# A change to a kernel

A Trainium2 kernel in raw Bass. Each change is traced through the code before it is run; then its result is given, and at the end why.

## The inputs

From the reference program:

~~~python
kernel_name = 'mk_lm_tower_d1_tok_ids768_r4_43e9fb'
~~~

The reference program's inputs, by name, type and shape:

~~~text
x: int32 [64, 128]
L0_tok_weight: float32 [50257, 192]
L0_attn_gate1: float32 []
L0_attn_in_proj_w: float32 [1030, 192]
L0_attn_conv_w: float32 [640, 4]
L0_attn_conv_b: float32 [640]
L0_attn_dt_bias: float32 [6]
L0_attn_A_log: float32 [6]
L0_attn_D: float32 [6]
L0_attn_norm_w: float32 [384]
L0_attn_out_proj_w: float32 [192, 384]
L0_ffn_Wsc: float32 [192, 4]
L0_ffn_bsc: float32 [4]
L0_ffn_W1c: float32 [4, 192, 768]
L0_ffn_b1c: float32 [4, 768]
L0_ffn_W2c: float32 [4, 768, 192]
L0_ffn_b2c: float32 [4, 192]
L0_ffn_Wsu: float32 [192, 4]
L0_ffn_bsu: float32 [4]
L0_ffn_W1u: float32 [4, 192, 768]
L0_ffn_b1u: float32 [4, 768]
L0_ffn_W2u: float32 [4, 768, 192]
L0_ffn_b2u: float32 [4, 192]
~~~

## The kernel

This version passes the check below. Parts that the changes do not touch are left out, as marked.

~~~python
from contextlib import ExitStack
import concourse.bass as bass
from concourse import mybir
F32 = mybir.dt.float32
I32 = mybir.dt.int32
BF16 = mybir.dt.bfloat16
ALU = mybir.AluOpType
ACT = mybir.ActivationFunctionType
AX = mybir.AxisListType
ds = bass.ds
P = 128
SEQS, L = 64, 128
NT = SEQS * L
D = 192
DB = D - P
GS = 4
NG = SEQS // GS
# ... lines 18 to 23 left out
F = 768
FC = F // P
FH = F // 2
NE = 4
CAP = NT // NE
LIST = NT
NLIST = NE * LIST + 2 * P
LINE = 16
DUMMY = NT
UT = 2
# ... lines 34 to 50 stand in the diff
LAST_SSD = NG + 1
KNOWN = 5
KNOWN_ROWS = GL * (2 * KNOWN - 1)
SW = 32
MAGIC = 12582912.0
QMAX, QEPS, LNEPS = 127.0, 1e-8, 1e-5
NO_SLOT = 40000.0
HPB = HEADS // 2
# ... lines 59 to 65 stand in the diff
def wait_apart(eng, sem, value, marks):
    if not (isinstance(value, int) and value <= 0):
        eng.wait_ge(sem, value)
        if not isinstance(value, int):
            eng.sem_inc(marks, 1)
class Chain:
    def __init__(self, eng, sem, turn, steps):
        self.eng, self.sem, self.base, self.steps, self.n = eng, sem, turn * steps, steps, 0
    def __call__(self, ins, marks=None):
        self.n += 1
        ins.then_inc(self.sem, 1)
        if marks is None:
# ... lines 78 to 83 stand in the diff
    if g is None or (g % 2 == 1 and g < NG - 1):
        return None
    return (g + 1) // 2, max(g - 1, 0) if g % 2 == 0 else g
def listed_turn(t):
    g = t - 5 if t <= LAST_SSD else t - 4
# ... lines 89 to 91 left out
def listed(p, n):
    groups = [1] + [2] * (NG // 2 - 1) + [1]
    return 16 * GS * sum(groups[p:n:2])
# ... lines 95 to 98 left out
def pipeline(body, turns=LAST_SSD + 1):
    for t in range(turns):
        body(t, *groups(t))
def build(nc, A, out):
    with ExitStack() as ctx:
        def sb(name, shape, dt=F32, c=ctx):
            return c.enter_context(nc.sbuf_tensor(name, shape, dt))
        def sem(name):
# ... lines 107 to 109 left out
        hr_dram = nc.dram_tensor("hr_dram", [NT + P, 2 * D], F32, kind="Internal").ap()
# ... lines 111 to 132 left out
        turn_of = [sb(f"turn_of{m}", [1, 2, 2 * TT[m] + 2], I32) for m in range(2)]
# ... lines 134 to 165 left out
        hx = sb("hx", [P, 4, GS, D], c=a)
# ... lines 167 to 178 left out
        hr = sb("hr", [P, 2, GS, 2 * D], c=a)
# ... lines 180 to 188 left out
        ids, ids_s = sb("ids", [P, 2, UT, LINE], I32), sb("ids_s", [P, 2, UT, LINE], I32)
        xg = sb("xg", [P, 2, UT, 2 * D])
        w1a_t, w1b_t = sb("w1a_t", [P, 2, F]), sb("w1b_t", [P, 2, FH])
        fx_a, fx_b = sb("fx_a", [P, TL]), sb("fx_b", [P, TL])
        ht = sb("ht", [P, 2, FC, TL])
        osb, res = sb("osb", [P, 2, UT, D]), sb("res", [P, 2, UT, D])
        og = sb("og", [P, 2, UT, D])
# ... lines 196 to 201 stand in the diff
        NC = NE * SEQS + NE
        cnt_a, cnt_b, ones_b, lt_b = (sb(n, [P, w], BF16) for n, w in (("cnt_a", NC), ("cnt_b", NC), ("ones_b", P), ("lt_b", P)))
        w1a_u = sb("w1a_u", [P, NE * F])
        w1b_u = sb("w1b_u", [P, NE * FH])
        w2s_u = sb("w2s_u", [P, NE * FC * D])
        b1s_u, b2s_u = sb("b1s_u", [P, NE * FC]), sb("b2s_u", [P, NE * D])
        tp, mm0, mm1, sg0, sg1, cx, yb, misc = (bank(n) for n in ("tp", "mm0", "mm1", "sg0", "sg1", "cx", "yb", "misc"))
# ... lines 209 to 211 left out
        hid, outp = ((mm0, mm1), (sg0, sg1)), (cx, yb)
        PFC, OUTC = 0, 128
        s_ids, s_wa, s_wc, s_wu, s_fill = sem("token_ids"), sem("weights_a"), sem("weights_c"), sem("weights_u"), sem("lists_filled")
        s_clear = sem("fill_values")
        s_const, s_prep, s_pe_, s_sig = sem("constants"), sem("prepared"), sem("exp_a_log"), sem("exp_gate")
        s_idx, s_q, s_rd = sem("gather_index"), sem("quant_scale"), sem("rounded")
        s_gath = [sem(f"gathered{p}") for p in range(2)]
        s_vr = sem("var1_s")
        s_ve, s_rstd, s_rs1, s_xn, s_hx = sem("stats1"), sem("rstd1_s"), sem("norm1_s"), sem("xn_s"), sem("hx_s")
        s_tr1, s_xt = sem("transposed1"), sem("xt_s")
        s_mm, s_ci, s_cv, s_xbc, s_z = sem("projected"), sem("conv_started"), sem("conv_done"), sem("xbc_s"), sem("z_s")
        s_zc = sem("z_copied")
        s_nr2 = sem("norm2_s")
        s_dab, s_u, s_dt = sem("dt_abs"), sem("dt_exp"), sem("dt_s")
        s_side, s_sdc, s_sdt = sem("side_products"), sem("side_copied"), sem("side_transposed")
        s_ct, s_rows, s_sg, s_e, s_cx, s_xd, s_m, s_yp, s_yd, s_y2 = (sem(n) for n in (
            "step_sums", "step_sum_rows", "seg_sums", "decays", "cb_and_x", "xd_s", "mixed", "y_product", "y_read", "y_gated"))
        s_sq, s_sd, s_rs, s_o, s_h1, s_ve2, s_rstd2, s_xn2 = (sem(n) for n in (
            "y_squared", "side_values", "rms", "out_product", "h1_s", "stats2", "rstd2_s", "xn2_s"))
        s_d, s_el, s_oh, s_pf, s_dest = (sem(n) for n in (
            "logits", "router_exp", "one_hot", "prefixes", "dest_s"))
        s_st = [sem(f"stored{p}") for p in range(2)]
        s_sc = [sem(f"listed{p}") for p in range(2)]
        c_pool = sem("pool_chain")
        ch = {n: sem(f"chain_{n}") for n in STEPS}
        s_cmp, s_cnt, s_tab, s_slot = sem("compared"), sem("counted"), sem("tiles_listed"), sem("slots_found")
        s_su = [sem(f"listed_u{p}") for p in range(2)]
        s_dts, s_free = sem("dt_values"), sem("stage_a_done")
        s_early = sem("early_units_listed")
        marks_dve, marks_pe, marks_pool, marks_act, marks_sp = (
            sem(f"marks_{n}") for n in ("dve", "pe", "pool", "act", "sp"))
        c_setup, c_find = sem("chain_setup"), sem("chain_lists")
        block = ctx.enter_context(nc.Block())
        hr_by_seq = hr_dram[0:NT, :].rearrange("(b l) c -> l b c", l=L)
        s_mean, s_wot, s_wots, s_fused, s_wy = (sem(n) for n in (
            "route_means", "w_out_transposed", "w_out_turned", "route_fused", "route_weights"))
        s_xw, s_lg = sem("route_from_x"), sem("route_values")
        n_wa = 16 * 21
        n_w = 16 * (2 + 4 * NE)
        f_w, f_t, f_x, f_m1, f_ge, f_m2, f_r, f_o = (sem(n) for n in (
            "unit_weights", "unit_transposed", "unit_x", "unit_hidden_product", "unit_gelu", "tile_out_product",
            "unit_rest", "tile_out"))
        f_id, f_is, f_g, f_og, f_s = ([sem(f"{n}{v}") for v in range(2)] for n in (
# ... lines 255 to 257 left out
        def turn(m, i, turn_, body):
            for v in range(2):
                body(m, i, v, turn_)
        def turns(eng, m, start, before, body):
            n = turn_count(eng, m)
            with eng.Fori(start, TT[m]) as i:
                with eng.If(i < n):
                    turn(m, i, i if m == 0 else i + before, body)
            return n
        def unit_back(m, i, v, before, lag):
            if lag == 1 and v == 1:
                return m, i, 0
            if m == 1 and isinstance(i, int) and i == 0:
                m, i = 0, before
            return m, i - 1, (v - lag) % 2
        def load_biases(eng, to, names, done):
            for dst_, name in zip(to, names):
                eng.dma_start(dst_[:, :], A[name]).then_inc(done, 16)
        def load_expert(eng, e, to, names, done):
            w1a_, w1b_, w2_ = to
            w1, w2 = (A[n] for n in names)
            eng.dma_start(w1a_[:, ds(e * F, F)], w1[ds(e, 1), 0:P, :].rearrange("e p f -> p (e f)")).then_inc(done, 16)
            for n in range(2):
                eng.dma_start(w1b_[n * DB:(n + 1) * DB, ds(e * FH, FH)],
                              w1[ds(e, 1), P:D, n * FH:(n + 1) * FH].rearrange("e p f -> p (e f)")).then_inc(done, 16)
            eng.dma_start(w2_[:, ds(e * FC * D, FC * D)].rearrange("p (c n) -> p c n", c=FC),
                          w2[ds(e, 1), :, :].rearrange("e (c p) n -> p (e c) n", p=P)).then_inc(done, 16)
        def experts_sp(sp, store):
            def lists_ready(m):
# ... lines 287 to 291 left out
                else:
                    for p in range(2):
                        sp.wait_ge(s_su[p], 16 * (LIST_V[p] * LIST_T + (1 - p) * (SEQS - sum(LIST_V) * LIST_T)))
            def load_ids(to, m, i, v, done):
                row = sp.value_load(turn_of[m][0:1, 0, ds(2 * i + v, 1)], min_val=0, max_val=NLIST - TL)
                rows = (list_c, list_u)[m][ds(row, TL), :].rearrange("(p t) o -> p t o", t=UT)
                sp.dma_start(to[:, v, :, :], rows).then_inc(done, 16)
            before = [0]
            def body(m, i, v, turn_):
                wait_apart(sp, f_g[v], 16 * UT * turn_, marks_sp)
                load_ids(ids, m, i, v, f_id[v])
                if not (isinstance(turn_, int) and turn_ < 1):
                    wait_apart(sp, f_s[v], 16 * UT * (turn_ - 1), marks_sp)
                    bm, bi, bv = unit_back(m, i, v, before[0], 2)
# ... lines 306 to 323 left out
            for v in range(2):
                wait_apart(sp, f_s[v], 16 * UT * (before[0] + n - 1), marks_sp)
# ... lines 326 to 366 left out
        def _(pool):
            chain = [0]
            def link(ins):
                chain[0] += 1
                ins.then_inc(c_pool, 1)
                pool.wait_ge(c_pool, chain[0])
# ... lines 373 to 413 left out
            def body(t, g1, g2, g3, g4, g5):
# ... lines 415 to 438 left out
                def route_y():
                    if g4 is None:
                        return
                    to = lgt[:, (g4 + 1) % RING, :, :]
# ... lines 443 to 446 left out
                def route():
                    if g4 is None:
                        return
                    to = lgt[:, (g4 + 1) % RING, :, :]
# ... lines 451 to 463 left out
                def list_tokens(part=None):
# ... lines 465 to 467 left out
                    b, first = of
# ... lines 469 to 472 left out
                    for j in range(n) if part is None else range(part * n // 2, (part + 1) * n // 2):
                        nc.gpsimd.indirect_dma_start(
                            out=list_c[:, :], out_offset=bass.IndirectOffsetOnAxis(ap=desti[:, p, j:j + 1], axis=0),
                            in_=tok[:, GS * first + j, :], in_offset=None).then_inc(s_sc[p], 16)
# ... lines 477 to 499 left out
                route_x()
                route_y()
                gate_y(2)
                norm2()
                list_tokens(1)
# ... lines 505 to 517 stand in the diff
                wait_apart(pool, f_id[v], 16 * (turn_ + 1), marks_pool)
                if m == 0 or isinstance(i, int):
                    wait_apart(pool, f_r, unit - 1, marks_pool)
                wait_apart(pool, f_t, unit - 1, marks_pool)
                rows = hr_dram[0:KNOWN_ROWS, :] if isinstance(unit, int) and unit < EARLY else hr_dram[:, :]
                for t in range(UT):
# ... lines 524 to 526 left out
            def gather_out(v, turn_):
                wait_apart(pool, f_is[v], 16 * (turn_ + 1), marks_pool)
                wait_apart(pool, f_r, 2 * turn_ + v - 1, marks_pool)
                for t in range(UT):
# ... lines 531 to 534 left out
            def scatter_unit(v, turn_):
                wait_apart(pool, f_is[v], 16 * (turn_ + 1), marks_pool)
                for t in range(UT):
                    wait_apart(pool, f_o, UT * (2 * turn_ + v) + t + 1, marks_pool)
                    nc.gpsimd.indirect_dma_start(
                        out=out_rows, out_offset=bass.IndirectOffsetOnAxis(ap=ids_s[:, v, t, 0:1], axis=0),
                        in_=osb[:, v, t, :], in_offset=None, bounds_check=NT - 1, oob_is_err=False).then_inc(f_s[v], 16)
            def common_landed():
                for v in range(2):
                    wait_apart(pool, f_s[v], 16 * UT * before[0], marks_pool)
            def unit_body(m, i, v, turn_):
                gather_unit(m, i, v, turn_)
                back = turn_ - 2 + v
                if not (isinstance(back, int) and back < 0):
# ... lines 549 to 555 stand in the diff
            nc.gpsimd.memset(zrow[:, :], 0.0)
            norm1(0)
            nc.gpsimd.memset(fill[:, :], DUMMY).then_inc(s_clear, 1)
            pool.wait_ge(s_clear, 1)
            pipeline(body)
            rms, route_y, norm2, list_tokens = body(NG + 2, *groups(NG + 2))
            rms()
            route_y()
            unit_body(0, 1, 0, 1)
# ... lines 565 to 569 left out
            unit_body(0, 2, 0, 2)
            list_tokens()
            unit_body(0, 2, 1, 2)
            turn(0, 3, 3, unit_body)
            for p in range(2):
                wait_apart(pool, s_st[p], CREDIT + 16 * (NG // 2), marks_pool)
            with pool.Fori(4, LISTING) as i:
# ... lines 577 to 583 stand in the diff
            before[0] = turns(pool, 0, LISTING + LIST_T, 0, unit_body)
            pool.wait_ge(s_tab, 2)
            turn(1, 0, before[0], unit_body)
            n1 = turn_count(pool, 1)
            with pool.Fori(1, TT[1]) as i:
# ... lines 589 to 603 left out
            for v in range(2):
                wait_apart(pool, f_s[v], 16 * UT * n, marks_pool)
        @block.scalar
        def _(act):
# ... lines 608 to 616 left out
            def body(t, g1, g2, g3, g4, g5):
# ... lines 618 to 714 left out
                def exp_logits():
                    if batch(g5) is None:
                        return
                    b, first = batch(g5)
# ... lines 719 to 759 left out
            def copy_x(unit):
                act.wait_ge(f_t, unit + 1)
# ... lines 762 to 771 left out
            def gelus(m, i, v, unit):
                b1_ = (b1s, b1s_u)[m]
                e = act.value_load(turn_of[m][0:1, 1, ds(2 * i + v, 1)], min_val=0, max_val=NE - 1)
                for step, chunks in enumerate(((0, 1, 3, 4), (2, 5))):
                    wait_apart(act, f_m1, 2 * unit + step + 1, marks_act)
# ... lines 777 to 780 left out
                    last.then_inc(f_ge, 1)
            def unit_body(m, i, v, turn_):
                unit = 2 * turn_ + v
                if not (isinstance(unit, int) and unit < 1):
                    gelus(*unit_back(m, i, v, before[0], 1), unit - 1)
                copy_x(unit)
# ... lines 787 to 820 left out
        def _(pe):
            mmul = nc.tensor.matmul
# ... lines 823 to 825 left out
            mmul(misc[:, 0:2 * NE], ones[0:DB, :], wr_b[:, :], start=False, stop=True).then_inc(s_mean, 1)
# ... lines 827 to 832 left out
            for c in range(ZT):
                to = misc[:, OUTC + 2 * NE * c:OUTC + 2 * NE * (c + 1)]
# ... lines 835 to 837 left out
            def transpose_x(v, turn_):
                pe.wait_ge(f_g[v], 16 * UT * (turn_ + 1))
# ... lines 840 to 843 left out
            def body(t, g1, g2, g3, g4, g5):
# ... lines 845 to 856 left out
                def step_sums():
# ... lines 858 to 861 left out
                    mmul(sg1[:, HPB * P:(HPB + 1) * P], drep[:, :], le[:, :], start=True, stop=True).then_inc(s_ct, 1)
# ... lines 863 to 898 left out
                def side_back():
# ... lines 900 to 908 left out
                    nc.tensor.transpose(misc[:, 0:P], side_s[:, :], ident[:, :]).then_inc(s_sdt, 1)
                def project(m):
# ... lines 911 to 925 left out
                    if m % 2 == 1:
                        for n in range(2):
                            r, c0 = slice(n * DB, (n + 1) * DB), column(m - 1 + n)
                            mmul(tile_bank(g2, m - 1 + n)[:, :], win_b[r, c0:c0 + P], xt_b[r, p, :], start=False, stop=True).then_inc(s_mm, 1)
# ... lines 930 to 941 left out
                def to_tp(half):
                    if g1 is None:
                        return
                    rows, c0 = (P, DB)[half], half * P
# ... lines 946 to 956 left out
                def prefixes():
# ... lines 958 to 960 left out
                    b, first = of
# ... lines 962 to 1019 left out
                project(6)
                cbx(3)
                out_product(1)
                to_tp(1)
                step_sums()
                project(7)
# ... lines 1026 to 1048 stand in the diff
                    wait(pe, f_o, UT * (unit - 1) + t + 1)
# ... lines 1050 to 1081 stand in the diff
            pe.wait_ge(s_early, 1)
            pe.wait_ge(s_zc, ZT * NG)
            pe.wait_ge(s_e, GS * NG)
            hidden_product(0, 0, 0, nothing)
            side, side_back, out_product, prefixes = body(NG + 2, *groups(NG + 2))
            side()
            pe.wait_ge(s_sdc, NG + 2)
            transpose_x(1, 0)
            side_back()
            out_product(0)
            hidden_product(0, 1, 1, nothing)
# ... lines 1093 to 1121 stand in the diff
            ts, tt, stt = v.tensor_scalar, v.tensor_tensor, v.scalar_tensor_tensor
            n_setup = [0]
            def link(ins):
                n_setup[0] += 1
                ins.then_inc(c_setup, 1)
                dve.wait_ge(c_setup, n_setup[0])
# ... lines 1128 to 1135 left out
            def norm_stats(x, st, mv, minus, var, link):
                link(row_stats(x, st, mv, link))
                ts(var, mv[:, :, 1], LNEPS, None, ALU.add)
                return ts(minus, mv[:, :, 0], -1.0, None, ALU.mult)
            def quantise(g):
                p, link = g % 2, Chain(dve, ch["quant"], g, STEPS["quant"])
                dve.wait_ge(s_gath[p], 64 * (g // 2 + 1))
                link(v.tensor_reduce(q1[:, 0, :], gath[:, p, :, :], AX.X, ALU.max, apply_absolute_value=True))
                wait(dve, s_rs1, g)
                link(ts(q1[:, 1, :], q1[:, 0, :], 1.0 / QMAX, QEPS, ALU.mult, ALU.max))
                wait(dve, s_rd, g)
                v.reciprocal(q1[:, 2, :], q1[:, 1, :]).then_inc(s_q, 1)
                link.end()
            def clip(g):
                p, link = g % 2, Chain(dve, ch["clip"], g, STEPS["clip"])
# ... lines 1151 to 1163 left out
            ts(nega[:, :], nega[:, :], -1.0, None, ALU.mult).then_inc(s_prep, 1)
# ... lines 1165 to 1171 left out
            v.tensor_copy(ysq[0:DB, 1, 0:ZT * P], cx[0:DB, 0:ZT * P]).then_inc(s_wots, 1)
            v.memset(wy[:, :, :], 0.0)
            def body(t, g1, g2, g3, g4, g5):
# ... lines 1175 to 1183 left out
                def side_read():
# ... lines 1185 to 1191 left out
                    v.tensor_copy(sd[:, slot, :, :], misc[:, 0:P].rearrange("p (j r) -> p j r", j=GS)[:, :, 0:SIDE]).then_inc(s_sd, 1)
# ... lines 1193 to 1199 left out
                def softplus():
# ... lines 1201 to 1218 left out
                    for jj in range(2):
                        for rep in range(2):
                            to = drep[:, :].rearrange("p (q b r) -> p q b r", q=2, b=2)
# ... lines 1222 to 1227 left out
                def conv(m):
# ... lines 1229 to 1234 left out
                    for back in range(1, TAPS):
                        ins = stt(out=dst_[:, :, back:L], in0=src[:, :, 0:L - back],
# ... lines 1237 to 1240 left out
                    ins.then_inc(s_cv, 1)
# ... lines 1242 to 1280 left out
                def stats2():
# ... lines 1282 to 1285 left out
                    norm_stats(lambda j: hr[:, g4 % 2, j, 0:D], st2, mv2, minus2[:, :], var2[:, :],
                               chains["h1"]).then_inc(s_ve2, 1)
                    chains["h1"].end()
                def logits():
# ... lines 1290 to 1293 left out
                    at = (first5 + 1) % RING
# ... lines 1295 to 1300 left out
                def pick():
# ... lines 1302 to 1304 left out
                    at = slice(GS * first5, GS * (g5 + 1))
# ... lines 1306 to 1313 left out
                    v.tensor_reduce(more[:, :], oh[:, 0:n5, 0, :].rearrange("p j e -> p e j"), AX.X, ALU.add).then_inc(s_oh, 1)
# ... lines 1315 to 1319 left out
                def places():
# ... lines 1321 to 1323 left out
                    b, first = of
# ... lines 1325 to 1387 left out
                if t == 0:
                    dve.wait_ge(s_fused, 1)
                    v.tensor_copy(wy[:, :, R8:R8 + 2 * NE],
                                  misc[:, OUTC:OUTC + ZT * 2 * NE].rearrange("p (c e) -> p c e", c=ZT)).then_inc(s_wy, 1)
# ... lines 1392 to 1395 left out
            def step_on(ins):
                nf[0] += 1
                ins.then_inc(c_find, 1)
                dve.wait_ge(c_find, nf[0])
            def turn_table(m, counts):
                if m == 1:
                    step_on(tt(lst[:, 0, :], counts, base_e[:, :], ALU.subtract))
                step_on(ts(lst[:, 1, :], lst[:, 0, :], float(TL - 1), 1.0 / TL, ALU.add, ALU.mult))
                step_on(ts(lst[:, 1, :], lst[:, 1, :], 0.5 - 0.5 / TL, MAGIC, ALU.subtract, ALU.add))
                step_on(ts(lst[:, 1, :], lst[:, 1, :], MAGIC, None, ALU.subtract))
                if m == 0:
                    step_on(tt(lst[:, 1, :], lst[:, 1, :], taken[:, :], ALU.subtract))
                    step_on(ts(lst[:, 2, 0:1], lst[:, 1, 0:1], float(EARLY), None, ALU.add))
                else:
                    step_on(ts(lst[:, 1, 0:1], lst[:, 1, 0:1], 1.0, None, ALU.max))
                    step_on(v.tensor_copy(lst[:, 2, 0:1], lst[:, 1, 0:1]))
                for e in range(1, NE):
                    step_on(tt(lst[:, 2, e:e + 1], lst[:, 2, e - 1:e], lst[:, 1, e:e + 1], ALU.add))
                step_on(ts(lst[:, 3, :], lst[:, 1, :], -float(TL), float(LIST), ALU.mult, ALU.add))
                at = slice(EARLY if m == 0 else 0, 2 * TT[m] + 2)
                r = trow[:, :, at]
                if m == 0:
                    step_on(tt(start_c[:, 0:NE - 1], taken[:, 1:NE], taken[:, 0:NE - 1], ALU.subtract))
                    step_on(stt(out=lst[:, 3, 0:NE - 1], in0=start_c[:, 0:NE - 1], scalar=float(TL), in1=lst[:, 3, 0:NE - 1],
                                op0=ALU.mult, op1=ALU.add))
                    step_on(ts(start_c[:, NE - 1:NE], taken[:, 0:1], -float(EARLY), float(TL), ALU.add, ALU.mult))
                    step_on(ts(r[:, 1, :], r[:, 0, :], float(TL), start_c[:, NE - 1:NE], ALU.mult, ALU.add))
                else:
                    step_on(ts(r[:, 1, :], r[:, 0, :], float(TL), None, ALU.mult))
                step_on(v.memset(r[:, 2, :], 0.0))
                for e in range(NE - 1):
                    step_on(ts(r[:, 3, :], r[:, 0, :], lst[:, 2, e:e + 1], None, ALU.is_ge))
                    tt(r[:, 2, :], r[:, 2, :], r[:, 3, :], ALU.add)
                    step_on(stt(out=r[:, 1, :], in0=r[:, 3, :], scalar=lst[:, 3, e:e + 1], in1=r[:, 1, :],
                             op0=ALU.mult, op1=ALU.add))
                v.tensor_copy(turn_of[m][:, 0, at], r[:, 1, :])
                v.tensor_copy(turn_of[m][:, 1, at], r[:, 2, :])
                step_on(ts(lst[:, 0, 0:1], lst[:, 2, NE - 1:NE], 1.0, 0.5, ALU.add, ALU.mult))
                step_on(ts(lst[:, 0, 0:1], lst[:, 0, 0:1], 0.25, MAGIC, ALU.subtract, ALU.add))
                ts(turns_n[m][:, :], lst[:, 0, 0:1], MAGIC, float(LEAST[m]), ALU.subtract, ALU.subtract).then_inc(s_tab, 1)
            def early_units():
# ... lines 1437 to 1439 left out
                step_on(ts(early[:, 1, :], early[:, 1, :], 0.5 - 0.5 / TL, MAGIC, ALU.subtract, ALU.add))
                step_on(ts(early[:, 1, :], early[:, 1, :], MAGIC, None, ALU.subtract))
# ... lines 1442 to 1444 left out
                step_on(ts(early[:, 3, :], early[:, 1, :], -float(TL), float(LIST), ALU.mult, ALU.add))
                r = trow[:, :, 0:EARLY]
                step_on(ts(r[:, 1, :], r[:, 0, :], float(TL), None, ALU.mult))
                step_on(v.memset(r[:, 2, :], 0.0))
                for e in range(NE - 1):
                    step_on(ts(r[:, 3, :], r[:, 0, :], early[:, 2, e:e + 1], None, ALU.is_ge))
                    tt(r[:, 2, :], r[:, 2, :], r[:, 3, :], ALU.add)
                    step_on(stt(out=r[:, 1, :], in0=r[:, 3, :], scalar=early[:, 3, e:e + 1], in1=r[:, 1, :],
                                op0=ALU.mult, op1=ALU.add))
                v.tensor_copy(turn_of[0][:, 0, 0:EARLY], r[:, 1, :])
                v.tensor_copy(turn_of[0][:, 1, 0:EARLY], r[:, 2, :]).then_inc(s_early, 1)
                step_on(ts(early[:, 4, :], early[:, 2, :], float(EARLY), None, ALU.min))
# ... lines 1457 to 1459 left out
            def unit_weights(m, i, v, unit):
                w1a_, w1b_ = ((w1a, w1b), (w1a_u, w1b_u))[m]
                e = dve.value_load(turn_of[m][0:1, 1, ds(2 * i + v, 1)], min_val=0, max_val=NE - 1)
                wait(dve, f_m1, 2 * (unit - 1))
                v_ = nc.vector
                v_.tensor_copy(w1a_t[:, v, :], w1a_[:, ds(e * F, F)])
                v_.tensor_copy(w1b_t[:, v, :], w1b_[:, ds(e * FH, FH)]).then_inc(f_w, 1)
            by_e = lambda t_: t_[:, :, :].rearrange("p b e -> p e b")
            confb = conf[:, :].unsqueeze(1).broadcast_to([P, NE, SEQS])
# ... lines 1469 to 1502 stand in the diff
                step_on(ts(tmp[:, :, :], tmp[:, :, :], -1.0, 1.0, ALU.mult, ALU.add))
                step_on(tt(tmp[:, :, :], tmp[:, :, :], by_e(ohc), ALU.mult))
                step_on(v.tensor_reduce(drop[:, :], tmp[:, :, :].rearrange("p e b -> p b e"), AX.X, ALU.add))
                step_on(tt(cmp_[:, :, :], by_e(ohu), drop[:, :].unsqueeze(1).broadcast_to([P, NE, SEQS]), ALU.mult))
                for e in range(NE):
                    last = v.tensor_tensor_scan(out=scn[:, e, :], data0=cmp_[:, e, :], data1=zero[:, :],
                                                initial=float(e * LIST // P), op0=ALU.add, op1=ALU.add)
                step_on(last)
                v.tensor_copy(cnt_a[:, NE * SEQS:NC], scn[:, :, SEQS - 1])
# ... lines 1512 to 1524 stand in the diff
                    dve.wait_ge(f_g[v], 16 * UT * (turn_ + 1))
                else:
                    dve.wait_ge(f_og[v], 16 * UT * (i + 1))
# ... lines 1528 to 1558 stand in the diff
                if first:
                    wait_apart(dve, f_w, unit + 1, marks_dve)
                    unit_weights(m, i, v, unit)
                finish_tiles(v, turn_ - 1)
                unit_weights(m, i if v == 0 else i + 1, 1 - v, unit + 1)
                if not first:
                    rest(m, i - 1 + v, 1 - v, turn_ - 1 + v)
            pipeline(body)
            unit_weights(0, 0, 1, 1)
            rest(0, 0, 0, 0)
# ... lines 1569 to 1571 left out
            rest(0, 0, 1, 0)
# ... lines 1573 to 1576 left out
            unit_weights(0, 1, 0, 2)
            finish_tiles(0, 0)
            places()
            rest(0, 1, 0, 1)
            unit_weights(0, 1, 1, 3)
# ... lines 1582 to 1584 left out
            finish_tiles(1, 0)
            rest(0, 1, 1, 1)
            unit_weights(0, FIRST, 0, 4)
            places()
            dve.wait_ge(s_dest, CREDIT + BATCHES)
            dve.sem_inc(s_free, 1)
            v.memset(cnt_a[:, :], 0.0)
            v.memset(cnt_b[:, :], 0.0)
            v.memset(ones_b[:, :], 1.0)
# ... lines 1594 to 1618 stand in the diff
            n = turns(dve, 1, 1, before[0], unique)
            finish_tiles(0, before[0] + n - 1)
            rest(1, n - 1, 1, before[0] + n - 1)
            finish_tiles(1, before[0] + n - 1)
_INS = ["x_t", "table", "w_in", "conv_w", "conv_b", "a_log", "d_skip", "norm_w", "gate", "w_out",
        "w_route", "w_dt", "w_sq", "side_c", "b_route", "seg_c", "w4", "iota", "base_e", "w1c", "w2c", "b1c", "b2c", "w1u", "w2u", "b1u", "b2u"]
def kernel(x, L0_tok_weight, L0_attn_gate1, L0_attn_in_proj_w, L0_attn_conv_w, L0_attn_conv_b, L0_attn_dt_bias,
# ... lines 1626 to 1634 left out
    def columns(*parts):
# ... lines 1636 to 1643 left out
    def by_part(b):
        return np.asarray(b).reshape(NE * FC, P).T
# ... lines 1646 to 1677 left out
~~~

## The check

Each version is built for the chip and then run in the instruction-level simulator with its race detector on. The run must end, and the outputs must be finite and agree with the reference within bounds. A version can fail by a data race, a semaphore race, a deadlock, NaN or inf, wrong values, a read of memory that it has not written, or a refusal by the build. The simulator fills memory that was never written with NaN and refuses most reads of bytes that still belong to an earlier tile. The race detector takes semaphore waits and drains, with what follows from them, as order. Queue order serves between TensorE's matmuls and transposes, except in the row-tile case below; on another engine it does not order a compute instruction's write after an earlier compute instruction's read, whatever the distance. It also counts as data races, when nothing orders them, two engines on one PSUM bank and 32-partition quadrant, reads included; two matmuls from different row tiles of one tiling mode into one bank and quadrant; and two Pool instructions in which different Q7 cores both read or both write the same 16 partitions, the cores being counted from each operand's start partition. A wait on an engine's compute instruction covers its earlier compute instructions. Most reads of SBUF or PSUM bytes last written under another tensor's name are refused, padding included.

## Change 1, to the kernel above

~~~diff
--- before.py
+++ after.py
@@ -34,17 +34,18 @@
 TL = UT * P
 TT = tuple((n // TL + NE + 1) // 2 for n in (NT, NT - CAP))
 LEAST = (NT // (2 * TL), 1)
-BITS = 28
+LEAST_KEY = 0.125
+BITS = 26
 R8, MSR, DTR = 0, 2 * NE, 2 * NE + 1
 XR = DTR + HEADS
 RING = 8
-RANKS = 4
-PER = 3
-SEARCH = BITS // (2 * PER)
+RANKS = 2
+PER = 4
 EARLY = 8
 FIRST = 2
-LISTING = FIRST + SEARCH + 2
-LIST_V = (4, 4)
+SEARCHED = FIRST + 5
+LISTING = SEARCHED
+LIST_V = (4, 3)
 LIST_T = SEQS // sum(LIST_V)
 CREDIT = 1
 BATCHES = NG // 2 + 1
@@ -59,7 +60,7 @@
 SIDE = XR + 2 * NE
 SERIES = (2.0, 0.666663159, 0.400248537, 0.279614188, 0.281746573)
 ROWS = 32
-STEPS = dict(norm=5, quant=2, clip=3, tap=10, soft=9, ssd=4, h1=2, pick1=1, pick2=6, place=2, find=6, route=4)
+STEPS = dict(norm=5, quant=2, clip=3, tap=10, soft=9, ssd=4, h1=2, pick1=1, pick2=6, place=2, find=10, route=4)
 def wait(eng, sem, value):
     if not (isinstance(value, int) and value <= 0):
         eng.wait_ge(sem, value)
@@ -78,6 +79,11 @@
             self.eng.wait_ge(self.sem, self.base + self.n)
         else:
             wait_apart(self.eng, self.sem, self.base + self.n, marks)
+    def go(self, ins):
+        self.n += 1
+        ins.then_inc(self.sem, 1)
+    def join(self, to=None):
+        self.eng.wait_ge(self.sem, self.base + (self.n if to is None else to))
     def end(self):
         assert self.n == self.steps, (self.n, self.steps)
 def batch(g):
@@ -196,6 +202,8 @@
         key, cmp_, eqk = sb("key", [P, NE, SEQS]), sb("cmp_", [P, NE, SEQS]), sb("eqk", [P, NE, SEQS])
         scn, tmp = sb("scn", [P, NE, SEQS]), sb("tmp", [P, NE, SEQS])
         thr, cand, tot, step, need = (sb(n, [P, NE]) for n in ("thr", "cand", "tot", "step", "need"))
+        base, won, got, lost, above_n = (sb(n, [P, NE]) for n in ("base", "won", "got", "lost", "above_n"))
+        cnt_s = sb("cnt_s", [P, NE], BF16)
         zero = sb("zero", [P, SEQS])
         drop = sb("drop", [P, SEQS])
         slotf = sb("slotf", [P, SEQS])
@@ -505,13 +513,15 @@
                 gate_y(3)
                 if t + 1 < NG:
                     norm1(t + 1)
-            def list_dropped(i, p, n):
-                c0 = i * sum(LIST_V) + p * LIST_V[0]
-                for c in range(c0, c0 + n):
+            def list_columns(p, columns):
+                for c in columns:
                     nc.gpsimd.indirect_dma_start(
                         out=list_u[:, :], out_offset=bass.IndirectOffsetOnAxis(ap=slot_u[:, c:c + 1], axis=0),
                         in_=tok[:, c, :], in_offset=None,
                         bounds_check=NE * LIST - 1, oob_is_err=False).then_inc(s_su[p], 16)
+            def list_dropped(i, p):
+                c0 = i * sum(LIST_V) + p * LIST_V[0]
+                list_columns(p, range(c0, c0 + LIST_V[p]))
             before = [0]
             def gather_unit(m, i, v, turn_):
                 unit = 2 * turn_ + v
@@ -549,7 +559,7 @@
                     scatter_unit(1 - v, back)
             def listing(m, i, v, turn_):
                 unit_body(m, i, v, turn_)
-                list_dropped(i - LISTING, v, LIST_V[v])
+                list_dropped(i - LISTING, v)
             for g in range(2):
                 gather(g)
             nc.gpsimd.iota(tok[:, :, :], pattern=[[L, SEQS], [0, LINE]], base=0, channel_multiplier=1)
@@ -577,7 +587,8 @@
                 turn(0, i, i, unit_body)
             unit_body(0, LISTING, 0, LISTING)
             wait_apart(pool, s_slot, 1, marks_pool)
-            list_dropped(0, 0, LIST_V[0])
+            list_dropped(0, 0)
+            list_columns(0, range(LIST_T * sum(LIST_V), SEQS))
             listing(0, LISTING, 1, LISTING)
             for i in range(LISTING + 1, LISTING + LIST_T):
                 turn(0, i, i, listing)
@@ -1026,23 +1037,32 @@
                 y(3)
             pipeline(body)
             before = [0]
+            def expert_of(m, i, v):
+                return pe.value_load(turn_of[m][0:1, 1, ds(2 * i + v, 1)], min_val=0, max_val=NE - 1)
             def hidden_product(m, v, unit, between):
+                def whole(c, first):
+                    for n in range(2):
+                        last = mmul(hid[n][c // 2][:, c % 2 * TL:(c % 2 + 1) * TL], w1a_t[:, v, (3 * n + c) * P:(3 * n + c + 1) * P],
+                                    fx_a[:, :], start=first, stop=not first)
+                    return last
+                def halves(c, first):
+                    for n in range(2):
+                        r = slice(n * DB, (n + 1) * DB)
+                        last = mmul(hid[n][c // 2][:, c % 2 * TL:(c % 2 + 1) * TL], w1b_t[r, v, c * P:(c + 1) * P],
+                                    fx_b[r, :], start=first, stop=not first)
+                    return last
                 pe.wait_ge(f_w, unit + 1 + m)
                 pe.wait_ge(f_x, unit + 1)
-                for step, cs in enumerate(((0, 1), (2,))):
-                    wait(pe, f_ge, 2 * unit - 1 + step)
-                    for c in cs:
-                        o = [hid[n][c // 2][:, c % 2 * TL:(c % 2 + 1) * TL] for n in range(2)]
-                        for n in range(2):
-                            mmul(o[n], w1a_t[:, v, (3 * n + c) * P:(3 * n + c + 1) * P], fx_a[:, :], start=True, stop=False)
-                        for n in range(2):
-                            r = slice(n * DB, (n + 1) * DB)
-                            last = mmul(o[n], w1b_t[r, v, c * P:(c + 1) * P], fx_b[r, :], start=False, stop=True)
-                    last.then_inc(f_m1, 1)
-                    if step == 0:
-                        between()
-            def unit_out(m, i, v, unit, between):
-                e = pe.value_load(turn_of[m][0:1, 1, ds(2 * i + v, 1)], min_val=0, max_val=NE - 1)
+                wait(pe, f_ge, 2 * unit - 1)
+                whole(0, True)
+                halves(0, False)
+                halves(1, True)
+                between()
+                whole(1, False).then_inc(f_m1, 1)
+                wait(pe, f_ge, 2 * unit)
+                whole(2, True)
+                halves(2, False).then_inc(f_m1, 1)
+            def unit_out(m, e, v, unit, between):
                 w2_ = (w2s, w2s_u)[m]
                 pe.wait_ge(f_ge, 2 * unit + 2)
                 for t in range(UT):
@@ -1050,32 +1070,40 @@
                     for k in range(FC):
                         last = mmul(outp[t][:, 0:D], ht[:, v, k, t * P:(t + 1) * P],
                                     w2_[:, ds(e * (FC * D) + k * D, D)], start=(k == 0), stop=(k == FC - 1))
-                        if t == 0 and k == FC // 2 - 1:
-                            between()
                     last.then_inc(f_m2, 1)
+                    if t == 0:
+                        between()
             def count(n):
                 pe.wait_ge(s_cmp, n + 1)
-                mmul(misc[:, 0:NC], ones_b[:, :], cnt_a[:, :], start=True, stop=False)
-                mmul(misc[:, 0:NC], lt_b[:, :], cnt_b[:, :], start=False, stop=True).then_inc(s_cnt, 1)
-            def unit_body(m, i, v, turn_, counts=(None, None, None)):
+                if n < BITS:
+                    mmul(misc[:, 0:NE], ones_b[:, :], cnt_s[:, :], start=True, stop=True).then_inc(s_cnt, 1)
+                else:
+                    mmul(misc[:, 0:NC], ones_b[:, :], cnt_a[:, :], start=True, stop=False)
+                    mmul(misc[:, 0:NC], lt_b[:, :], cnt_b[:, :], start=False, stop=True).then_inc(s_cnt, 1)
+            def unit_body(m, i, v, turn_, counts=(None,) * PER):
                 unit = 2 * turn_ + v
                 def counted(n):
                     return lambda: None if counts[n] is None else count(counts[n])
+                out = not (isinstance(unit, int) and unit < 2)
+                if out:
+                    om, oi, ov = unit_back(m, i, v, before[0], 2)
+                    e = expert_of(om, oi, ov)
                 if not (isinstance(unit, int) and unit < 1):
                     bm, bi, bv = unit_back(m, i, v, before[0], 1)
                     hidden_product(bm, bv, unit - 1, counted(0))
                 transpose_x(v, turn_)
-                if not (isinstance(unit, int) and unit < 2):
-                    bm, bi, bv = unit_back(m, i, v, before[0], 2)
-                    unit_out(bm, bi, bv, unit - 2, counted(1))
-                else:
-                    counted(1)()
-                counted(2)()
+                counted(1)()
+                if out:
+                    unit_out(om, e, ov, unit - 2, counted(2))
+                counted(3)()
             def searching(m, i, v, turn_):
-                first = PER * (2 * i + v - 1 - 2 * FIRST)
-                unit_body(m, i, v, turn_, [None if isinstance(n, int) and not 0 <= n < BITS + RANKS else n
-                                      for n in range(first, first + PER)] if isinstance(first, int)
-                     else [first + n for n in range(PER)])
+                at = 2 * (i - FIRST) + v - 1
+                counts = [n if 0 <= n < BITS else None for n in range(PER * at, PER * (at + 1))]
+                if at == BITS // PER:
+                    counts[PER - 1] = BITS
+                if at == BITS // PER + 1:
+                    counts[PER - 2] = BITS + 1
+                unit_body(m, i, v, turn_, counts)
             def nothing():
                 pass
             pe.wait_ge(s_wc, n_w)
@@ -1093,29 +1121,29 @@
             out_product(1)
             pe.wait_ge(s_xd, GS * NG)
             pe.wait_ge(s_yd, GS * NG)
-            unit_out(0, 0, 0, 0, nothing)
+            unit_out(0, expert_of(0, 0, 0), 0, 0, nothing)
             prefixes()
             transpose_x(0, 1)
             hidden_product(0, 0, 2, nothing)
             _, _, _, prefixes = body(NG + 3, *groups(NG + 3))
             transpose_x(1, 1)
-            unit_out(0, 0, 1, 1, nothing)
+            unit_out(0, expert_of(0, 0, 1), 1, 1, nothing)
             prefixes()
             turn(0, FIRST, FIRST, searching)
             turn(0, FIRST + 1, FIRST + 1, searching)
             pe.wait_ge(s_tab, 1)
-            with pe.Fori(FIRST + 2, FIRST + SEARCH + 1) as i:
+            for i in range(FIRST + 2, SEARCHED):
                 turn(0, i, i, searching)
-            turn(0, FIRST + SEARCH + 1, FIRST + SEARCH + 1, searching)
-            before[0] = turns(pe, 0, FIRST + SEARCH + 2, 0, unit_body)
+            before[0] = turns(pe, 0, SEARCHED, 0, unit_body)
             pe.wait_ge(s_tab, 2)
             pe.wait_ge(s_wu, n_w)
             turn(1, 0, before[0], unit_body)
             n = turns(pe, 1, 1, before[0], unit_body)
             end = 2 * (before[0] + n)
-            hidden_product(1, 1, end - 1, lambda: None)
+            experts = [expert_of(1, n - 1, v) for v in range(2)]
+            hidden_product(1, 1, end - 1, nothing)
             for v in range(2):
-                unit_out(1, n - 1, v, end - 2 + v, lambda: None)
+                unit_out(1, experts[v], v, end - 2 + v, nothing)
         @block.vector
         def _(dve):
             v = nc.vector
@@ -1469,34 +1497,55 @@
             eb = lambda t_: t_[:, :].unsqueeze(2).broadcast_to([P, NE, SEQS])
             cnt = lambda t_: t_[:, 0:NE * SEQS].rearrange("p (e b) -> p e b", e=NE)
             counts = cnt(misc)
+            def row_counts():
+                with nc.allow_low_precision(reason="whole numbers up to 64"):
+                    return v.tensor_reduce(cnt_s[:, :], cmp_[:, :, :], AX.X, ALU.add)
+            def tested(link):
+                link.go(stt(out=won[:, :], in0=misc[:, 0:NE], scalar=float(CAP), in1=cand[:, :], op0=ALU.is_ge, op1=ALU.mult))
+            def failed(link):
+                link.go(stt(out=lost[:, :], in0=got[:, :], scalar=float(CAP), in1=got[:, :], op0=ALU.is_lt, op1=ALU.mult))
             def search(t):
                 link = Chain(dve, ch["find"], t, STEPS["find"])
                 dve.wait_ge(s_cnt, t + 1)
-                link(v.tensor_reduce(tot[:, :], counts, AX.X, ALU.add))
-                link(ts(tot[:, :], tot[:, :], float(CAP), None, ALU.is_ge))
-                link(tt(tot[:, :], tot[:, :], step[:, :], ALU.mult))
-                link(tt(thr[:, :], thr[:, :], tot[:, :], ALU.add))
-                link(ts(step[:, :], step[:, :], 0.5, None, ALU.mult))
-                link(tt(cand[:, :], thr[:, :], step[:, :], ALU.add))
+                tested(link)
+                link.go(stt(out=tot[:, :], in0=misc[:, 0:NE], scalar=float(CAP), in1=step[:, :], op0=ALU.is_ge, op1=ALU.mult))
+                link.join(2)
+                link.go(tt(cand[:, :], tot[:, :], base[:, :], ALU.add))
+                link.go(v.tensor_copy(got[:, :], misc[:, 0:NE]))
+                link.join(3)
+                link.go(tt(cmp_[:, :, :], key[:, :, :], eb(cand), ALU.is_ge))
+                link.go(tt(thr[:, :], thr[:, :], won[:, :], ALU.max))
+                link.join(5)
+                row_counts().then_inc(s_cmp, 1)
+                link.go(ts(step[:, :], step[:, :], 0.5, None, ALU.mult))
+                failed(link)
+                link.join(7)
+                link.go(stt(out=base[:, :], in0=step[:, :], scalar=0.5, in1=thr[:, :], op0=ALU.mult, op1=ALU.add))
+                link.join(8)
+                link.go(tt(above_n[:, :], above_n[:, :], lost[:, :], ALU.max))
                 link.end()
-                tt(cnt(cnt_a), key[:, :, :], eb(cand), ALU.is_ge).then_inc(s_cmp, 1)
-            def above():
-                dve.wait_ge(s_cnt, BITS + 1)
+            def threshold():
+                link = Chain(dve, ch["find"], BITS - 1, STEPS["find"])
+                dve.wait_ge(s_cnt, BITS)
+                link.go(v.tensor_copy(got[:, :], misc[:, 0:NE]))
+                tested(link)
+                link.join()
+                failed(link)
+                link.go(tt(thr[:, :], thr[:, :], won[:, :], ALU.max))
+                link.join()
+                link.go(tt(above_n[:, :], above_n[:, :], lost[:, :], ALU.max))
+                link.join()
                 tt(cmp_[:, :, :], key[:, :, :], eb(thr), ALU.is_gt)
                 step_on(tt(eqk[:, :, :], key[:, :, :], eb(thr), ALU.is_equal))
-                v.tensor_copy(cnt(cnt_a), cmp_[:, :, :]).then_inc(s_cmp, 1)
-            def at_threshold():
-                dve.wait_ge(s_cnt, BITS + 2)
-                step_on(v.tensor_reduce(tot[:, :], counts, AX.X, ALU.add))
-                step_on(ts(need[:, :], tot[:, :], -1.0, float(CAP), ALU.mult, ALU.add))
+                ts(need[:, :], above_n[:, :], -1.0, float(CAP), ALU.mult, ALU.add)
+                v.tensor_copy(cnt(cnt_b), eqk[:, :, :])
                 for e in range(NE):
                     last = v.tensor_tensor_scan(out=scn[:, e, :], data0=eqk[:, e, :], data1=zero[:, :], initial=0.0,
                                                 op0=ALU.add, op1=ALU.add)
                 step_on(last)
-                v.tensor_copy(cnt(cnt_b), eqk[:, :, :])
                 tt(cnt(cnt_a), scn[:, :, :], eqk[:, :, :], ALU.subtract).then_inc(s_cmp, 1)
             def dropped():
-                dve.wait_ge(s_cnt, BITS + 3)
+                dve.wait_ge(s_cnt, BITS + 1)
                 step_on(tt(tmp[:, :, :], counts, eb(need), ALU.is_lt))
                 step_on(tt(tmp[:, :, :], tmp[:, :, :], eqk[:, :, :], ALU.mult))
                 step_on(tt(tmp[:, :, :], tmp[:, :, :], cmp_[:, :, :], ALU.add))
@@ -1512,13 +1561,12 @@
                 v.tensor_copy(cnt(cnt_b), cmp_[:, :, :])
                 tt(cnt(cnt_a), scn[:, :, :], cmp_[:, :, :], ALU.subtract).then_inc(s_cmp, 1)
             def slots():
-                dve.wait_ge(s_cnt, BITS + 4)
+                dve.wait_ge(s_cnt, BITS + RANKS)
                 step_on(tt(tmp[:, :, :], counts, cmp_[:, :, :], ALU.mult))
                 step_on(v.tensor_reduce(slotf[:, :], tmp[:, :, :].rearrange("p e b -> p b e"), AX.X, ALU.add))
                 step_on(ts(drop[:, :], drop[:, :], -NO_SLOT, NO_SLOT, ALU.mult, ALU.add))
                 step_on(tt(slotf[:, :], slotf[:, :], drop[:, :], ALU.add))
                 v.tensor_copy(slot_u[:, :], slotf[:, :]).then_inc(s_slot, 1)
-                turn_table(1, misc[0:1, NE * SEQS:NC])
             def rest(m, i, v, turn_):
                 e = dve.value_load(turn_of[m][0:1, 1, ds(2 * i + v, 1)], min_val=0, max_val=NE - 1)
                 if m == 0:
@@ -1528,31 +1576,54 @@
                 wait_apart(dve, f_o, UT * (2 * turn_ + v - 1), marks_dve)
                 tt(res[:, v, :, :], xg[:, v, :, 0:D] if m == 0 else og[:, v, :, :],
                    (b2s, b2s_u)[m][:, ds(e * D, D)].unsqueeze(1).broadcast_to([P, UT, D]), ALU.add).then_inc(f_r, 1)
+            def finish_tile(v, turn_, t):
+                unit = 2 * turn_ + v
+                if t == 0:
+                    wait(dve, f_s[v], 16 * UT * turn_)
+                    dve.wait_ge(f_r, unit + 1)
+                dve.wait_ge(f_m2, UT * unit + t + 1)
+                tt(osb[:, v, t, :], outp[t][:, 0:D], res[:, v, t, :], ALU.add).then_inc(f_o, 1)
             def finish_tiles(v, turn_):
-                unit = 2 * turn_ + v
-                wait(dve, f_s[v], 16 * UT * turn_)
-                dve.wait_ge(f_r, unit + 1)
                 for t in range(UT):
-                    dve.wait_ge(f_m2, UT * unit + t + 1)
-                    tt(osb[:, v, t, :], outp[t][:, 0:D], res[:, v, t, :], ALU.add).then_inc(f_o, 1)
-            def search_step(n):
-                if not isinstance(n, int) or n < BITS:
-                    search(n)
-                elif n < BITS + RANKS:
-                    (above, at_threshold, dropped, slots)[n - BITS]()
-            def common(m, i, v, turn_, first=None):
-                unit = 2 * turn_ + v
-                if not (isinstance(unit, int) and unit < 2):
-                    finish_tiles(v, turn_ - 1)
-                if first is not None:
-                    search_step(first - 1)
-                    search_step(first)
-                unit_weights(m, i if v == 0 else i + 1, 1 - v, unit + 1)
+                    finish_tile(v, turn_, t)
+            def common(m, i, v, turn_):
+                finish_tiles(v, turn_ - 1)
+                unit_weights(m, i if v == 0 else i + 1, 1 - v, 2 * turn_ + v + 1)
                 rest(m, i, v, turn_)
-                if first is not None:
-                    search_step(first + 1)
-            def searching(m, i, v, turn_):
-                common(m, i, v, turn_, PER * (2 * i + v - 2 * FIRST))
+            def rest_before(i, v):
+                rest(0, i - 1 + v, 1 - v, i - 1 + v)
+            def weights_after(i, v):
+                unit_weights(0, i + v, 1 - v, 2 * i + v + 1)
+            def searching(i, v):
+                first = PER * (2 * (i - FIRST) + v - 1)
+                search(first)
+                if first > 0:
+                    rest_before(i, v)
+                search(first + 1)
+                weights_after(i, v)
+                search(first + 2)
+                finish_tile(v, i - 1, 0)
+                search(first + 3)
+                finish_tile(v, i - 1, 1)
+            def found(i, v):
+                search(BITS - 2)
+                rest_before(i, v)
+                threshold()
+                weights_after(i, v)
+                finish_tiles(v, i - 1)
+            def ranked(i, v):
+                rest_before(i, v)
+                dropped()
+                weights_after(i, v)
+                finish_tile(v, i - 1, 0)
+                slots()
+                finish_tile(v, i - 1, 1)
+            def tabled(i, v):
+                rest_before(i, v)
+                weights_after(i, v)
+                turn_table(1, misc[0:1, NE * SEQS:NC])
+                finish_tiles(v, i - 1)
+                rest(0, i, v, i)
             def unique(m, i, v, turn_):
                 unit = 2 * turn_ + v
                 first = v == 0 and isinstance(i, int)
@@ -1594,25 +1665,29 @@
             v.tensor_copy(lt_b[:, :], lt[:, :])
             v.memset(zero[:, :], 0.0)
             v.memset(og[:, :, :, :], 0.0)
-            step_on(v.memset(step[:, :], 1.0))
-            step_on(v.memset(thr[:, :], 0.0))
+            v.memset(step[:, :], 0.5)
+            v.memset(thr[:, :], LEAST_KEY)
+            v.memset(above_n[:, :], 0.0)
+            v.memset(cand[:, :], LEAST_KEY + 0.5)
+            v.memset(base[:, :], LEAST_KEY + 0.25)
             step_on(tt(key[:, :, :], by_e(ohc), confb, ALU.mult))
             step_on(stt(out=key[:, :, :], in0=by_e(ohc), scalar=1.0, in1=key[:, :, :], op0=ALU.subtract, op1=ALU.add))
-            step_on(tt(cand[:, :], thr[:, :], step[:, :], ALU.add))
-            tt(cnt(cnt_a), key[:, :, :], eb(cand), ALU.is_ge).then_inc(s_cmp, 1)
+            step_on(tt(cmp_[:, :, :], key[:, :, :], eb(cand), ALU.is_ge))
+            row_counts().then_inc(s_cmp, 1)
             finish_tiles(0, 1)
             unit_weights(0, FIRST, 1, 5)
             rest(0, FIRST, 0, FIRST)
             turn_table(0, None)
             dve.wait_ge(s_tab, 1)
-            search_step(0)
-            search_step(1)
-            searching(0, FIRST, 1, FIRST)
-            with dve.Fori(FIRST + 1, FIRST + SEARCH) as i:
-                turn(0, i, i, searching)
-            turn(0, FIRST + SEARCH, FIRST + SEARCH, searching)
-            turn(0, FIRST + SEARCH + 1, FIRST + SEARCH + 1, searching)
-            before[0] = turns(dve, 0, FIRST + SEARCH + 2, 0, common)
+            searching(FIRST, 1)
+            for i in range(FIRST + 1, FIRST + 3):
+                for v_ in range(2):
+                    searching(i, v_)
+            searching(FIRST + 3, 0)
+            found(FIRST + 3, 1)
+            ranked(FIRST + 4, 0)
+            tabled(FIRST + 4, 1)
+            before[0] = turns(dve, 0, SEARCHED, 0, common)
             dve.wait_ge(s_tab, 2)
             dve.wait_ge(s_wu, n_w)
             turn(1, 0, before[0], unique)
~~~

### Trace

1. The diff, in order.
 - Constants: `BITS` 28→26, `PER` 3→4, `RANKS` 4→2, `SEARCHED`=`LISTING`=7, `LIST_V`=(4,3), so `LIST_T`=9; `find=10`.
 - `Chain.go`/`join` added.
 - New SBUF: `base, won, got, lost, above_n`, and `cnt_s` (BF16).
 - Pool: listing split into `list_columns`, plus leftover columns.
 - PE: `expert_of` hoisted, `hidden_product` reordered over mm0/mm1/sg0/sg1, `unit_out` takes `e`, `count` writes `misc[:, 0:NE]` below `BITS`, `searching` unrolled.
 - DVE: `search` rewritten, `threshold` replaces `above`/`at_threshold`, `finish_tile` split out, schedule unrolled, `turn_table(1)` moved to `tabled`.
 - Initial values changed.

2. Is the chain count right? In `search`: `won` 1, `tot` 2, join(2), `cand` 3, `got` 4, join(3), `cmp_` 5, `thr` 6, join(5), `row_counts`, `step` 7, `lost` 8, join(7), `base` 9, join(8), `above_n` 10. `end()` finds 10. Searches 0..24 give 250, and `threshold` uses base 25*10=250 and joins at 252, 254, 255. The counts agree.

3. Does an access slip between joins? Reads after writes: `cand` reads `tot` (join 2) and last trip's `base` (9, covered by this trip's join 2). `cmp_` needs `cand` (join 3). `row_counts` needs `cmp_` (join 5). `base` needs `step` 7 and `thr` 6 (join 7). `above_n` needs `lost` 8 (join 8). Writes after reads: `won` is rewritten after `thr` read it (previous join 7), `got` after `lost` read it (previous join 8), `lost` after `above_n` (join 2 of the new trip), `cand` after instruction 1 read it (join 2), and `cmp_` after the previous `row_counts` (previous join 7). `cnt_s` is rewritten only after `s_cnt`. All are closed.

4. Can PE overwrite `misc` under its readers? The reads are 1, 2 and 4. `row_counts().then_inc(s_cmp, 1)` follows `join(5)`, so they have completed before `count` proceeds. In `threshold`, the copy and `tested` are joined before the final `s_cmp`. Closed.

5. Semaphore numbers. `s_cmp`: 1 initially, 26 after search 24, 27 from `threshold`, 28 from `dropped`. `count(n)` waits n+1: 26 for n=25, 27 for n=26, 28 for n=27. `threshold` waits `s_cnt` 26, `dropped` 27, `slots` 28. PE with at=2(i-2)+v-1: (2,0) none; (2,1) 0..3; (4,0) 12..15; (5,0) 20..23; (5,1) gives 24, 25, None, 26; (6,0) gives 27 at place 2; (6,1) none. DVE `first` is 0,4,8,12,16,20, then 24 in `found`. They match.

6. Could the interleaving deadlock? Take body unit u=2i+v. PE: `hidden_product(u-1)` needs `f_w`>=u, which the previous body gave. `search(first)` needs only place 0. `rest(u-1)` needs `f_o`>=2(u-2), units up to u-3, finished in the previous body (u=6 needs 8, and u=5 finishes unit 3). Place 1 follows `transpose_x(u)`, whose gather needs `f_r`>=u-1, given by `rest(u-2)`. `weights_after` makes unit u+1 and needs `f_m1`>=2u, reached before place 1. Place 2 follows tile 0 of `unit_out(u-2)`, which needs `f_o`>=2(u-3)+1. `finish_tile(...,0)` then needs `f_m2` already issued. Place 3 follows tile 1, which needs `f_o` of unit u-3. The scatter of u-4 that `f_s` asks for stands in Pool body u-1. No cycle.

7. The end of the search. u=11: `found` issues 27 before `finish_tiles`, and PE counts 26 after unit 9. u=12: `dropped` runs before `finish_tile`, and place 2 needs 28, already sent; `slots` follows. u=13: `tabled` does rest 12, weights 14, the table, finish 11, rest 13. `common` at 14 then starts with finish 12, weights 15, rest 14. No unit is missed or doubled.

8. `hidden_product` in PSUM. Chunks 0 and 1 share bank mm0 (and sg0). `whole(0,True)` and `halves(0,False)` complete chunk 0, and `halves(1,True)` clears the bank's bits afterwards. The PSUM page of the Trainium skill says `first_mm` clears bits, not data, and chunk 0 takes no more matmuls. `whole(1,False)` finds chunk 1's bits set and adds. Is a second row tile put in one bank? For chunks 0 and 1 `halves` sends rows 0-63 to mm0 and 64-127 to sg0, always the same pair, and for chunk 2 to mm1 and sg1; the change between 128-row and 64-row modes in a bank occurred before as well, from chunk 0's halves to chunk 1's whole. `f_m1` still follows both chunks, and each bank still waits for its gelu.

9. Are the values the same? Row counts are at most 64, exact in bf16, and the reduce sits under `allow_low_precision`. `base`=`thr`+step/2, so a won trip yields `thr'`+step'. With `thr` in [0.25,0.5) fp32 spacing is 2^-25: at the last trip the candidate rounds to `thr'` (wins, harmless) or to `thr'`+2^-25, already failed. In [0.5,1) the last two trips behave alike. The largest count below `CAP` is that of the lowest failed candidate, which equals keys above `thr`, so `need` is right. If an expert has fewer than `CAP` tokens, `thr` stays 0.125 and `above_n` is its full count. Non-members have key -1. This rests on `conf` being a top-of-four probability, at least 0.25; its computing lines are left out.

10. First writers. `step`, `thr`, `above_n`, `cand`, `base` are memset and covered by the next `step_on`. `won`, `got`, `lost`, `tot` are written before being read. `cnt_a`'s last NE columns are zero from the memset until `dropped` writes them; `cnt_b`'s stay zero. `turn_table(1)` reads `misc` after count 27, and no later PE write to `misc` is printed. SBUF grows by about 88 bytes a partition before padding.

11. Listing. Columns i*7+4p for i=0..8 cover 0..62, and `range(63, 64)` adds 63. `s_su[0]` gets 4*9+1=37 DMAs and `s_su[1]` 27; SP waits 16*(36+1) and 16*27. The turns end at 15, inside `LEAST[0]`=16.

12. Operands. Each `stt` has one PSUM input on DVE, legal. `expert_of` reads unit u-2's entry, written before `s_early`, `s_tab` 1 or 2 as needed: unit 10 reads entry 8, after the `s_tab` wait. More unrolled `value_load` calls may strain registers; no printed line shows a limit.

13. Weighing: no fault is found. The riskiest new access is `base` carried between trips, closed by the next `link.join(2)`; next is `misc` reuse, closed by `link.join(5)` before `s_cmp`. The residual risk is the unseen `conf` range and register use. The forecast is that the version passes.

Verdict before the run: it passes the check (chance of passing: 85 in 100).

### Result

The version passed the check. It also gave the right result on a Trainium2 chip.

## Why change 1 passed

A near version failed with a data race:

~~~text
RaceCondition: Single-core race (core 0)
WRITE(cand) without proper synchronization with prior op READ(cand) which is DVE instruction #1575, but this WRITE is only synchronized with DVE instructions through #1574.
Prior Instruction I-13603 : DVE TensorScalarPtr out=[dt.float32@won_set:[[4, 128], [1, 4]]] in=[dt.float32@misc_set:[[512, 128], [1, 4]], 2048, dt.float32@cand_set:[[4, 128], [1, 4]]] op0=AluOpType.is_ge reverse0=False op1=AluOpType.mult reverse1=False apply_transpose=False is_tensor_scalar_addr=False is_scalar_tensor_tensor=True is_tensor_tensor_scan=False negate_second_output=False  update:S[chain_find]++1
[cut]
~~~

From that version to this one:

~~~diff
--- before.py
+++ after.py
@@ -1508,7 +1508,7 @@
                 link = Chain(dve, ch["find"], t, STEPS["find"])
                 dve.wait_ge(s_cnt, t + 1)
+                tested(link)
                 link.go(stt(out=tot[:, :], in0=misc[:, 0:NE], scalar=float(CAP), in1=step[:, :], op0=ALU.is_ge, op1=ALU.mult))
-                tested(link)
-                link.join(1)
+                link.join(2)
                 link.go(tt(cand[:, :], tot[:, :], base[:, :], ALU.add))
                 link.go(v.tensor_copy(got[:, :], misc[:, 0:NE]))
~~~

The easiest place to break is `search`, where `cand` is both tested and replaced within one trip. `tested(link)` reads `cand` as chain instruction 1, and the product into `tot` is instruction 2. `link.join(2)` then waits for both before `link.go(tt(cand[:, :], tot[:, :], base[:, :], ALU.add))` overwrites `cand`.

The near version issued `tot` first and `tested` second, then waited with `link.join(1)`. That covered the value of `tot` but not the read of `cand`. Its message says so: WRITE(cand) against READ(cand) of DVE instruction #1575, synchronised only through #1574. The prior instruction printed has output `won_set` and inputs `misc_set` and `cand_set`, which is `tested`.

The rule comes from the check's text: on an engine other than TensorE, queue order does not order a compute instruction's write after an earlier compute instruction's read. A wait on an engine's compute instruction does cover its earlier compute instructions.

The other reuses in `search` are covered too. `base`, written as instruction 9, is read after the next trip's `join(2)`. The `misc` reads 1, 2 and 4 are covered by `join(5)` before `row_counts().then_inc(s_cmp, 1)` lets PE write again.

The trace in hindsight. Step 3 decided it: "`cand` after instruction 1 read it (join 2)" is exactly the order that the near version lacked. Step 4 closed the `misc` reuse, and the counts in steps 2, 5, 6, 7 and 11 hold on recount.

Step 12 is false in "Each `stt` has one PSUM input": `failed` reads `got` twice, and the `base` update reads `step` and `thr`, so these have no PSUM input. They are legal all the same.

Step 6 is also off by one body where it says that the previous body gave `f_w`>=u. `weights_after` in body u makes unit u+1, so the weights of unit u-1 come from body u-2, or from the setup before the search. They come earlier than step 6 says, so its finding of no cycle stands.

Step 9 rested on left-out lines for the range of `conf`; the pass settles it for the inputs tested, not for every input. Step 12's doubt about registers is settled, since the version was built and ran.

To carry over. When chained waits on a Vector queue are thinned so that one wait covers several instructions, check for each overwritten operand that the wait's number reaches its last reader, as well as the producer of the new value.
